# Attention and gate pipeline of the fused graph layer: software-pipeline stagger, fp32 row-sum and gate matmuls, first expert's split moved to GpSimd, padding-block writes moved

A Trainium2 kernel in raw Bass, reviewed for correctness before it was run.

## The reference

~~~python
import numpy as np
import jax
import jax.numpy as jnp
def _softmax(x, axis=-1):
    return jax.nn.softmax(x, axis=axis)
def _gelu(x):
    return jax.nn.gelu(x, approximate=True)
def _silu(x):
    return jax.nn.silu(x)
def _sigmoid(x):
    return jax.nn.sigmoid(x)
def _layernorm(x, axis=-1, eps=1e-05):
    m = jnp.mean(x, axis=axis, keepdims=True)
    v = jnp.var(x, axis=axis, keepdims=True)
    return (x - m) / jnp.sqrt(v + eps)
def _scatter_add(tgt, idx, src, axis=0):
    return tgt.at[idx].add(src)
def _segment_sum(src, seg, n):
    return jax.ops.segment_sum(src, seg, n)
kernel_name = 'mk_gps_d1_gnn_r8_dbdb60'
def setup_inputs(seed: int=0):
    np.random.seed(seed)
    _w = jnp.asarray
    def _rec_inputs():
        import jax
        import jax.numpy as jnp
        _gk = jax.random.key(seed)
        x = -6.415e-05 + 1 * jax.random.normal(jax.random.fold_in(_gk, 1), (1250, 1024), jnp.float32)
        src = jax.random.randint(jax.random.fold_in(_gk, 2), (20000,), 0, 1250, jnp.int32)
        dst = jnp.minimum((1250 * jax.random.uniform(jax.random.fold_in(_gk, 3), (20000,)) ** 2.0).astype(jnp.int32), 9999)
        _o = jnp.argsort(dst, stable=True)
        src = src[_o]
        dst = dst[_o]
        return (x, src, dst)
    x, src, dst = _rec_inputs()
    def _L0_gnn_setup():
        import jax, jax.numpy as jnp
        import numpy as np
        NEG_SLOPE = 0.1
        EPS = 1e-05
        key = jax.random.key(seed)
        k1, k2, k3, k4, k5 = jax.random.split(key, 5)
        N, E, DIN, DOUT = (1250, 20000, 1024, 1024)
        x = jax.random.normal(k1, (N, DIN), dtype=jnp.float32)
        W = jax.random.normal(k2, (DIN, DOUT), dtype=jnp.float32) * 0.02
        a = jax.random.normal(k3, (1, 2 * DOUT), dtype=jnp.float32) * 0.02
        src = jax.random.randint(k4, (E,), 0, N, dtype=jnp.int64)
        dst = jax.random.randint(k5, (E,), 0, N, dtype=jnp.int64)
        return {'x': x, 'W': W, 'a': a, 'src': src, 'dst': dst}
    _L0_gnn_all = _L0_gnn_setup()
    _L0_gnn_in = {k: v for k, v in _L0_gnn_all.items() if k in ('W', 'a')}
    del _L0_gnn_all
    def _L0_mix_setup():
        import jax, jax.numpy as jnp
        import numpy as np
        B, N, D = (4, 512, 1024)
        key = jax.random.key(seed)
        kx, kql, kqr, kk, kv = jax.random.split(key, 5)
        std = 1.0 / D
        return {'x': jax.random.normal(kx, (B, N, D), dtype=jnp.float32), 'w_query_left': jax.random.normal(kql, (D, D), dtype=jnp.float32) * std, 'w_query_right': jax.random.normal(kqr, (D, D), dtype=jnp.float32) * std, 'w_key': jax.random.normal(kk, (D, D), dtype=jnp.float32) * std, 'w_value': jax.random.normal(kv, (D, D), dtype=jnp.float32) * std}
    _L0_mix_all = _L0_mix_setup()
    _L0_mix_in = {k: v for k, v in _L0_mix_all.items() if k in ('w_query_left', 'w_query_right', 'w_key', 'w_value')}
    del _L0_mix_all
    def _L0_ffn_setup():
        import jax, jax.numpy as jnp
        import numpy as np
        B, S, D, E, K = (4, 256, 1024, 8, 2)
        EPS, W_THRES, TEMP = (0.0001, 0.1, 1.0)
        key = jax.random.key(seed)
        k1, k2, k3, k4, k5 = jax.random.split(key, 5)
        x = jax.random.normal(k1, (B, S, D), dtype=jnp.float32)
        gate_W = jax.random.normal(k2, (D, E), dtype=jnp.float32) * 0.02
        gate_b = jnp.zeros((E,), dtype=jnp.float32)
        expert_W = jax.random.normal(k3, (E, D, D), dtype=jnp.float32) * 0.02
        expert_b = jnp.zeros((E, D), dtype=jnp.float32)
        return {'x': x, 'gate_W': gate_W, 'gate_b': gate_b, 'expert_W': expert_W, 'expert_b': expert_b}
    _L0_ffn_all = _L0_ffn_setup()
    _L0_ffn_in = {k: v for k, v in _L0_ffn_all.items() if k in ('gate_W', 'gate_b', 'expert_W', 'expert_b')}
    del _L0_ffn_all
    return {'x': x, 'src': src, 'dst': dst, 'L0_gnn_W': _L0_gnn_in['W'], 'L0_gnn_a': _L0_gnn_in['a'], 'L0_mix_w_query_left': _L0_mix_in['w_query_left'], 'L0_mix_w_query_right': _L0_mix_in['w_query_right'], 'L0_mix_w_key': _L0_mix_in['w_key'], 'L0_mix_w_value': _L0_mix_in['w_value'], 'L0_ffn_gate_W': _L0_ffn_in['gate_W'], 'L0_ffn_gate_b': _L0_ffn_in['gate_b'], 'L0_ffn_expert_W': _L0_ffn_in['expert_W'], 'L0_ffn_expert_b': _L0_ffn_in['expert_b']}
def reference(x, src, dst, L0_gnn_W, L0_gnn_a, L0_mix_w_query_left, L0_mix_w_query_right, L0_mix_w_key, L0_mix_w_value, L0_ffn_gate_W, L0_ffn_gate_b, L0_ffn_expert_W, L0_ffn_expert_b):
    import jax
    import jax.numpy as jnp
    def _L0_gnn_ref(x, W, a, src, dst):
        import jax, jax.numpy as jnp
        import numpy as np
        NEG_SLOPE = 0.1
        EPS = 1e-05
        N = x.shape[0]
        d = W.shape[1]
        h = x @ W
        a_l, a_r = (a[0, :d], a[0, d:])
        al = h @ a_l
        ar = h @ a_r
        e = jnp.exp(-jax.nn.leaky_relu(al[src] + ar[dst], negative_slope=NEG_SLOPE))
        rowsum = jax.ops.segment_sum(e, src, num_segments=N)
        h_prime = jax.ops.segment_sum(e[:, None] * h[dst], src, num_segments=N)
        h_prime = h_prime / (rowsum[:, None] + EPS)
        return jax.nn.elu(h_prime)
    def _L0_mix_ref(x, w_query_left, w_query_right, w_key, w_value):
        import jax, jax.numpy as jnp
        import numpy as np
        B, N, D = (4, 512, 1024)
        query_left = jnp.einsum('bnd,de->bne', x, w_query_left)
        query_right = jnp.einsum('bnd,de->bne', x, w_query_right)
        key = jnp.einsum('bnd,de->bne', x, w_key)
        value = jnp.einsum('bnd,de->bne', x, w_value)
        query = query_left * query_right
        kv_attn = jnp.einsum('bnd,bne->bde', key, value)
        linear_attn = jnp.einsum('bnd,bde->bne', query, kv_attn)
        return linear_attn
    def _L0_ffn_ref(x, gate_W, gate_b, expert_W, expert_b):
        import jax, jax.numpy as jnp
        import numpy as np
        B, S, D, E, K = (4, 256, 1024, 8, 2)
        EPS, W_THRES, TEMP = (0.0001, 0.1, 1.0)
        scores = jnp.maximum((x @ gate_W + gate_b) / TEMP, EPS)
        p = jax.nn.softmax(scores, axis=-1)
        _, topk_idx = jax.lax.top_k(p, K)
        topk_mask = jax.nn.one_hot(topk_idx, E, dtype=p.dtype).sum(-2) > 0
        w = jnp.maximum(p, W_THRES)
        w_gather = jnp.take_along_axis(w, topk_idx, axis=-1)
        total = jax.lax.stop_gradient(w_gather.sum(-1, keepdims=True))
        w = w / total
        comb = jnp.where(topk_mask, w, jnp.zeros_like(w))
        y = jnp.einsum('bsd,edf->bsef', x, expert_W) + expert_b
        out = jnp.einsum('bsef,bse->bsf', y, comb) / K
        return out
    xn = _layernorm(x, axis=-1)
    x = x + _L0_gnn_ref(xn, L0_gnn_W, L0_gnn_a, src, dst) + _L0_mix_ref(xn[None], L0_mix_w_query_left, L0_mix_w_query_right, L0_mix_w_key, L0_mix_w_value)[0]
    x = x + _L0_ffn_ref(_layernorm(x, axis=-1)[None], L0_ffn_gate_W, L0_ffn_gate_b, L0_ffn_expert_W, L0_ffn_expert_b)[0]
    return x
_drawn_inputs = setup_inputs
def setup_inputs(seed=0):
    import zlib
    import numpy as np
    out = dict(_drawn_inputs(seed))
    spreads = {'L0_ffn_gate_b': (0.0, 0.592), 'L0_ffn_expert_b': (0.0, 0.8)}
    factors = {'L0_mix_w_query_left': 8.0,
     'L0_mix_w_query_right': 8.0,
     'L0_mix_w_key': 8.0,
     'L0_mix_w_value': 8.0,
     'L0_gnn_a': 8.0}
    for name, (base, spread) in spreads.items():
        noise = np.random.default_rng([zlib.crc32(name.encode()), seed]).standard_normal(out[name].shape)
        drawn = base * np.exp(spread * noise) if base else spread * noise
        out[name] = jnp.asarray(drawn.astype(out[name].dtype))
    for name, factor in factors.items():
        out[name] = (out[name] * factor).astype(out[name].dtype)
    return out
~~~

## The kernel before

This version passed the check below.

Parts that the change does not touch are left out, as marked.

~~~python
from contextlib import ExitStack
import concourse.bass as bass
from concourse import mybir
def gps_layer(nc, x, src, dst, gnn_W, gnn_a, w_ql, w_qr, w_key, w_value, gate_W, gate_b, expert_W, expert_b, out):
    f32, f32r = mybir.dt.float32, mybir.dt.float32r
    f16, i32, i16 = mybir.dt.float16, mybir.dt.int32, mybir.dt.int16
    ALU, ACT, AX = mybir.AluOpType, mybir.ActivationFunctionType, mybir.AxisListType
    P = 128
    N, D = x.shape
    E = src.shape[0]
    NE = expert_b.shape[0]
    NT = (N + P - 1) // P
    KB = D // P
    HALF = 512
    NH = D // HALF
    MB = HALF // P
    ROWS = [min(P, N - t * P) for t in range(NT)]
    EP = 125
    EC = E // EP
    assert EP * EC == E
    NB = 7
    CK = 4
    GE = CK * P
    NG = (E + NT * GE) // GE
    NG += NG % 2
    NC = NG * CK
    NW = (N + 3) // 4 * 4
    NEG_SLOPE, GNN_EPS, LN_EPS, GATE_EPS, W_THRES, TOPK = 0.1, 1e-5, 1e-5, 1e-4, 0.1, 2
    NBLK = (TOPK * N + NE * P) // P
    NSLOT = NBLK + 1
    F32_MAX = 3.4028234e38
    SCOLS = [(c, min(HALF, NW - c)) for c in range(0, NW, HALF)]
    base = (nc.sbuf_base + 31) // 32 * 32
    RING, BIG, ACC, RAW, QT, SMALL = 0, 16384, 36864, 47104, 49152, 52224
    ctx = ExitStack()
    with ctx:
        def at(name, word, shape, dt=f32):
            return nc.alloc_sbuf_tensor_at(name, shape, dt, offset=base + 4 * word)
        small_at = [SMALL]
        def small(name, shape, dt=f32):
            words = 1
            for s in shape[1:]:
# ... lines 43 to 47 left out
        def sem(name):
            return ctx.enter_context(nc.semaphore(name))
# ... lines 50 to 55 left out
        UPPER = [sum(KB - i for i in range(m)) * P for m in range(KB)]
        NUP = UPPER[-1] + P
        LOWER = {}
# ... lines 59 to 61 left out
        NLOW = len(LOWER) * P
# ... lines 63 to 104 left out
        HS = 8
        hot_r = at("hot_r", QT, [P, HS, P], f16)
        hot_c = at("hot_c", QT + 512, [P, HS, 2, NC], f16)
        QE = QT + 512 + HS * NC
# ... lines 109 to 116 left out
        att_lo = at("att_lo", ACC + 5120, [P, 2, NT, P], f32r)
        hp = at("hp", ACC + 7680, [P, 2, D])
        mix_in = at("mix_in", RAW, [P, 2, D])
        x_in = at("x_in", QT, [P, 2, D])
        hneg = at("hneg", QT + 2 * D, [P, D])
        xn2 = at("xn2", RING + 7680, [P, 2, D])
        xg_hi = at("xg_hi", RING + 9728, [P, KB, P], f32r)
        xg_lo = at("xg_lo", RING + 10752, [P, KB, P], f32r)
        gw = at("gw", RING + 11776, [P, KB, NE])
        gw_hi = at("gw_hi", RING + 11840, [P, KB, NE], f32r)
        gw_lo = at("gw_lo", RING + 11904, [P, KB, NE], f32r)
        e_hi = [at("e_hi0", RING, [P, KB, D], f32r), at("e_hi1", BIG, [P, KB, D], f32r)]
        e_lo = [at("e_lo0", RING + KB * D, [P, KB, D], f32r), at("e_lo1", BIG + KB * D, [P, KB, D], f32r)]
        e_raw = at("e_raw", BIG + 2 * KB * D, [P, KB, D])
        EX = BIG + 3 * KB * D
        gx = at("gx", EX, [P, D])
        lt_hi = at("lt_hi", EX + D, [P, KB, P], f32r)
# ... lines 134 to 139 left out
        G = RAW
# ... lines 141 to 174 left out
        tri2 = gate("tri2", [P, P])
        io16 = gate("io16", [P, P], f16)
        tok_r = gate("tok_r", [P, 2 * NT, P], f16)
        tok_c = gate("tok_c", [P, 2 * NT, NSLOT], f16)
        ident = small("ident", [P, P])
        ones = small("ones", [P, P])
        ones_r = small("ones_r", [P, 2], f32r)
        stats = small("stats", [P, 2, 6])
        mvx = small("mvx", [P, 2, 2])
        sdx = small("sdx", [P, 2])
        mv = small("mv", [P, 2])
        mean = small("mean", [P, NT])
        rstd = small("rstd", [P, NT])
# ... lines 188 to 204 left out
        ps = ctx.enter_context(nc.psum_tensor("ps", [P, 8, HALF], f32))
        kv_d = nc.dram_tensor("kv_d", (D, D), f32).ap()
        mix_d = nc.dram_tensor("mix_d", (N, D), f32).ap()
        x2_d = nc.dram_tensor("x2_d", (N, D), f32).ap()
        xn2_d = nc.dram_tensor("xn2_d", (N, D), f32).ap()
        y_d = nc.dram_tensor("y_d", ((NBLK + 1) * P, D), f32).ap()
        def half(w, h):
            return w.rearrange("(k p) n -> p k n", p=P)[:, :, h * HALF:(h + 1) * HALF]
        CH = [half(w_value, 0), half(w_key, 0), half(w_key, 1), half(w_value, 1), half(w_key, 0), half(w_key, 1),
              half(w_ql, 0), half(w_qr, 0), half(w_ql, 1), half(w_qr, 1), half(kv_d, 0), half(kv_d, 1),
              half(gnn_W, 0), half(gnn_W, 1)]
        C_KV, C_W, C_EXP = 10, 12, 14
        UNITS = 4
# ... lines 218 to 221 left out
        G_PIECES = []
# ... lines 223 to 229 left out
        LOW_KEYS = list(LOWER)
        LOW_BANKS = [LOW_KEYS[i:i + 4] for i in range(0, len(LOW_KEYS), 4)]
# ... lines 232 to 246 left out
        for t in range(NT + 3):
            if t < NT:
                gnn_job[t] = len(owner)
                owner.extend(["dve", "act", "act"])
            if 2 <= t < NT + 2:
                tr_job[t - 2] = len(owner)
                owner.extend(["dve"] * 2)
        def released(n):
            return (s_free_act if owner[n] == "act" else s_free_dve), owner[:n + 1].count(owner[n])
        def qt_job(t, i):
            return first["QTMIX"] + (0 if t == 0 else 4 * t - 2) + i
        def mix_job(t, h):
            return first["QTMIX"] + (4 + 4 * t if t < NT - 1 else 4 * NT - 2) + h
# ... lines 260 to 272 left out
        s_tri, s_tot, s_totp, s_pos = sem("s_tri"), sem("s_tot"), sem("s_totp"), sem("s_pos")
        s_ph, s_ph_used, s_tab_done, s_nodes = sem("s_ph"), sem("s_ph_used"), sem("s_tab_done"), sem("s_nodes")
        s_z, s_e, s_att, s_atthi, s_attlo = sem("s_z"), sem("s_e"), sem("s_att"), sem("s_atthi"), sem("s_attlo")
        s_mx = [sem(f"s_mx{i}") for i in range(2)]
        s_rsum, s_x2, s_xm = sem("s_rsum"), sem("s_x2"), sem("s_xm")
        s_x2s = [sem(f"s_x2s{i}") for i in range(2)]
        s_var, s_sd, s_gwhi, s_gwlo = sem("s_var"), sem("s_sd"), sem("s_gwhi"), sem("s_gwlo")
        s_xn2d = [sem(f"s_xn2d{i}") for i in range(2)]
        s_xg, s_gate_used, s_scores, s_gate, s_gexp = sem("s_xg"), sem("s_gate_used"), sem("s_scores"), sem("s_gate"), sem("s_gexp")
        s_tri2, s_gtot, s_gtotp, s_gpos, s_toks, s_tokp, s_route = (sem(n) for n in (
            "s_tri2", "s_gtot", "s_gtotp", "s_gpos", "s_toks", "s_tokp", "s_route"))
        s_er = [sem(f"s_er{k}") for k in range(KB)]
        s_bias = [sem(f"s_bias{i}") for i in range(2)]
# ... lines 286 to 300 left out
        GNN_END = gnn_job[NT - 1] + 3
# ... lines 302 to 307 left out
        def _(sp):
# ... lines 309 to 353 left out
            for t in range(NT + 1):
# ... lines 355 to 359 left out
                if t == 0:
                    sp.wait_ge(s_full, first["H1"] + NT)
                    sp.dma_start(gw[:, :, :], gate_W.rearrange("(k p) e -> p k e", p=P)).then_inc(s_gw, 16)
                    sp.dma_start(gb[:, :], gate_b.rearrange("(o e) -> o e", o=1).partition_broadcast(P)).then_inc(s_gw, 16)
                if t >= 1:
                    i = t - 1
                    sp.wait_ge(s_xn2, NT + i + 1)
                    sp.dma_start(xn2_d[i * P:i * P + ROWS[i], :], xn2[0:ROWS[i], i % 2, :]).then_inc(s_xn2d[i % 2], 16)
                    sp.dma_start(x2_d[i * P:i * P + ROWS[i], :], x_in[0:ROWS[i], i % 2, :]).then_inc(s_x2s[i % 2], 16)
            def load_expert(e):
                for k in range(KB):
                    if e >= 1:
                        sp.wait_ge(s_elo, KB * (e - 1) + k + 1)
                    sp.dma_start(e_raw[:, k, :], expert_W[e, k * P:(k + 1) * P, :]).then_inc(s_er[k], 16)
            def load_bias(e):
                sp.dma_start(bias[:, e % 2, :], expert_b[e:e + 1, :].partition_broadcast(P)).then_inc(s_bias[e % 2], 16)
# ... lines 376 to 378 left out
            load_bias(0)
            load_bias(1)
            load_expert(1)
            sp.sem_inc(s_ys, 16)
            sp.wait_ge(s_route, 1)
            first_block = [sp.value_load(bounds[0:1, e:e + 1], min_val=0, max_val=NBLK) for e in range(NE + 1)]
            for i in range(2):
                sp.wait_ge(s_xn2d[i], 16 * (NT // 2))
            with sp.Fori(first_block[NE], NBLK + 1) as i:
                sp.dma_start(y_d[bass.ds(i * P, P), :], xn2_d[0:P, :]).then_inc(s_rest, 16)
            for e in range(NE):
                if e + 2 < NE:
                    load_expert(e + 2)
                if 1 <= e < NE - 1:
                    load_bias(e + 1)
                with sp.Fori(first_block[e], first_block[e + 1]) as i:
                    sp.wait_ge(s_ye, i * 2 + 4)
                    sp.dma_start(y_d[bass.ds(i * P, P), :], y[:, :]).then_inc(s_ys, 16)
                    sp.sem_inc(s_rest, 16)
                if e == NE - 2:
                    for i in range(2):
                        sp.wait_ge(s_x2s[i], 16 * (NT // 2))
                    for t in range(NT):
                        sp.dma_start(x2[0:ROWS[t], t, :], x2_d[t * P:t * P + ROWS[t], :]).then_inc(s_x2r, 16)
            for t in range(NT):
                sp.wait_ge(s_finw, t + 1)
# ... lines 405 to 407 left out
        def _(pool):
            nc.gpsimd.memset(ident[:, :], 0.0).then_inc(s_pool, 1)
            nc.gpsimd.memset(ones[:, :], 1.0).then_inc(s_const, 1)
            pool.wait_ge(s_pool, 1)
            nc.gpsimd.affine_select(out=ident[:, :], in_=ident[:, :], compare_op=ALU.not_equal, fill=1.0,
                                    base=0, pattern=[[-1, P]], channel_multiplier=1).then_inc(s_const, 1)
            nc.gpsimd.iota(rank[:, :], [[-1, NE]], base=NE, channel_multiplier=0,
                           allow_small_or_imprecise_dtypes=True).then_inc(s_const, 1)
            nc.gpsimd.memset(tri[:, :], 0.0).then_inc(s_pool, 1)
            pool.wait_ge(s_pool, 2)
            nc.gpsimd.affine_select(out=tri[:, :], in_=tri[:, :], compare_op=ALU.is_ge, fill=1.0,
                                    base=0, pattern=[[-1, P]], channel_multiplier=1).then_inc(s_tri, 1)
            nc.gpsimd.iota(tiles10[:, :], [[1, NT]], base=0, channel_multiplier=0,
                           allow_small_or_imprecise_dtypes=True).then_inc(s_tri, 1)
            nc.gpsimd.iota(iota16[:, :], [[1, NC]], base=0, channel_multiplier=0,
                           allow_small_or_imprecise_dtypes=True).then_inc(s_tri, 1)
            pool.wait_ge(s_wlo, UNITS * C_EXP)
            nc.gpsimd.iota(nodes16[:, :], [[1, NT * P]], base=1, channel_multiplier=0,
                           allow_small_or_imprecise_dtypes=True)
            pool.wait_ge(s_diag, NT)
            nc.gpsimd.memset(zeros16[:, :], 0.0)
            nc.gpsimd.iota(iota128[:, :], [[1, P]], base=0, channel_multiplier=0,
                           allow_small_or_imprecise_dtypes=True).then_inc(s_nodes, 1)
            nc.gpsimd.memset(hexp[:, :], -0.5).then_inc(s_pool, 1)
            pool.wait_ge(s_pool, 3)
            for t in range(NT):
                pool.wait_ge(s_mx[t % 2], 32 * (t // 2 + 1))
                v = x_in[0:ROWS[t], t % 2, :]
                nc.gpsimd.tensor_tensor(v, v, mix_in[0:ROWS[t], t % 2, :], ALU.add).then_inc(s_xm, 1)
                pool.wait_ge(s_var, NT + t + 1)
                nc.gpsimd.tensor_tensor(nt2[:, :], mv[:, 1:2], hexp[:, :], ALU.pow).then_inc(s_sd, 1)
            pool.wait_ge(s_x2, NT)
            for i in range(2):
                pool.wait_ge(s_x2s[i], 16 * (NT // 2))
            nc.gpsimd.memset(tri2[:, :], 0.0).then_inc(s_pool, 1)
            pool.wait_ge(s_pool, 4)
            nc.gpsimd.affine_select(out=tri2[:, :], in_=tri2[:, :], compare_op=ALU.is_ge, fill=1.0,
                                    base=0, pattern=[[-1, P]], channel_multiplier=1).then_inc(s_tri2, 1)
            nc.gpsimd.iota(tok[:, :], [[P, NT]], base=0, channel_multiplier=1,
                           allow_small_or_imprecise_dtypes=True).then_inc(s_tri2, 1)
            nc.gpsimd.iota(io16[:, :], [[1, P]], base=0, channel_multiplier=0,
                           allow_small_or_imprecise_dtypes=True).then_inc(s_tri2, 1)
            pool.wait_ge(s_route, 1)
            for i in range(2):
                pool.wait_ge(s_xn2d[i], 16 * (NT // 2))
            n_blocks = pool.value_load(bounds[0:1, NE:NE + 1], min_val=NE, max_val=NBLK)
            def gather(i):
                nc.gpsimd.tensor_copy(tok_now[:, :], tok_of[:, bass.ds(i, 1)]).then_inc(s_tok, 1)
                pool.wait_ge(s_tok, i + 1)
                pool.sem_inc(s_tok_in, 1)
                nc.gpsimd.indirect_dma_start(out=gx[:, :], out_offset=None, in_=xn2_d,
                                             in_offset=bass.IndirectOffsetOnAxis(ap=tok_now[:, :], axis=0)).then_inc(s_gx, 16)
            gather(0)
            with pool.Fori(1, n_blocks + 1) as i:
                pool.wait_ge(s_tr, i * 2)
                gather(i)
            pool.wait_ge(s_ys, n_blocks * 16 + 16)
            pool.wait_ge(s_rest, (NBLK + 1) * 16)
            pool.wait_ge(s_mm, n_blocks * 3)
            pool.sem_inc(s_tok_in, 1)
            pool.wait_ge(s_elo, KB * NE)
            for t in range(NT):
                for c in range(2):
# ... lines 471 to 474 left out
        def _(act):
            def split_hi(u):
# ... lines 477 to 480 left out
                if c >= 2 and r == 0 and c in ring_free:
                    act.wait_ge(s_full, ring_free[c])
                nc.scalar.copy(w_hi[c % 2][:, 2 * r:2 * r + 2, :], w_raw[:, u % 2]).then_inc(s_whi, 1)
            def evac(n, dst_ap, rows=P, cols=HALF):
                act.wait_ge(s_full, n + 1)
                i = nc.scalar.copy(dst_ap, ps[0:rows, n % NB, 0:cols])
                if owner[n] == "act":
                    i.then_inc(s_free_act, 1)
                else:
                    i.then_inc(s_hi, 1)
            act.wait_ge(s_const, 3)
            nc.scalar.copy(ones_r[:, :], ones[:, 0:2])
            for t in range(NT + 1):
                if t < NT:
                    act.wait_ge(s_var, t + 1)
                    nc.scalar.activation(sdx[0:ROWS[t], t % 2:t % 2 + 1], mvx[0:ROWS[t], t % 2, 1:2], ACT.Sqrt).then_inc(s_sd, 1)
                if t >= 1:
                    act.wait_ge(s_xn, t)
                    nc.scalar.copy(xn_hi[0:ROWS[t - 1], t - 1, :], acc[0:ROWS[t - 1], t - 1, :]).then_inc(s_xhi, 1)
            u = 0
            for i, (m, lo, w) in enumerate(G_PIECES):
# ... lines 502 to 524 left out
            for t in range(NT):
                for g in range(2):
# ... lines 527 to 529 left out
                    nc.scalar.copy(xt_hi[:, MB * g:MB * g + MB, t * P:t * P + w],
                                   ps[:, n % NB, :].rearrange("p (b c) -> p b c", c=P)[:, :, 0:w]).then_inc(s_hi, 1)
            for h in range(NH):
                for t in range(NT):
# ... lines 534 to 542 left out
            for t in range(NT):
                for g in range(2):
# ... lines 545 to 549 left out
                    nc.scalar.copy(qt_hi[:, q % 3, :, 0:w],
                                   ps[:, n % NB, :].rearrange("p (b c) -> p b c", c=P)[:, :, 0:w]).then_inc(s_hi, 1)
                if t == 0:
                    for _ in range(UNITS):
# ... lines 554 to 568 left out
            for t in range(NT):
                act.wait_ge(s_free_act, released(first["H1"] + t)[1])
                nc.scalar.copy(h_hi[0:ROWS[t], t, :], acc[0:ROWS[t], t, :]).then_inc(s_hhi, 1)
            for t in range(NT):
                if t == NT - 1:
                    act.wait_ge(s_z, 1)
                    nc.scalar.activation(att[:, 0], att[:, 0], ACT.Exp, scale=-1.0).then_inc(s_e, 1)
                act.wait_ge(s_counted, t + 1)
                nc.scalar.copy(cnt[:, t, :], ps[:, 3 * (t % 2):3 * (t % 2) + 3, :].rearrange("p b c -> p (b c)")[:, 0:NW]).then_inc(s_cnt, 1)
            act.wait_ge(s_gw, 32)
            nc.scalar.copy(gw_hi[:, :, :], gw[:, :, :]).then_inc(s_gwhi, 1)
            for t in range(NT + 3):
                if t < NT:
                    act.wait_ge(s_att, t + 1)
                    if t >= 2:
                        act.wait_ge(s_full, gnn_job[t - 2] + 3)
                    nc.scalar.copy(att_hi[:, t % 2], att[:, t % 2]).then_inc(s_atthi, 1)
                if t + 1 < NT:
                    act.wait_ge(s_z, t + 2)
                    v = att[:, (t + 1) % 2]
                    nc.scalar.activation(v, v, ACT.Exp, scale=-1.0).then_inc(s_e, 1)
                if 1 <= t <= NT:
                    i = t - 1
                    w = ROWS[i]
                    act.wait_ge(s_rsum, i + 1)
                    if i >= 1:
                        act.wait_ge(s_x2, i)
                    for h in range(NH):
                        n = gnn_job[i] + 1 + h
                        act.wait_ge(s_full, n + 1)
                        c = slice(h * HALF, (h + 1) * HALF)
                        nc.scalar.activation(hneg[0:w, c], ps[0:w, n % NB, :], ACT.Exp, scale=rsum[0:w, i:i + 1])
                        nc.scalar.activation(hp[0:w, i % 2, c], ps[0:w, n % NB, :], ACT.Copy, bias=1.0,
                                             scale=rsum[0:w, i:i + 1]).then_inc(s_free_act, 1)
                if t >= 3:
                    i = t - 3
                    w = ROWS[i]
                    if i >= 1:
                        act.wait_ge(s_gate_used, i)
                    for g in range(2):
                        n = tr_job[i] + g
                        act.wait_ge(s_full, n + 1)
                        nc.scalar.copy(xg_hi[:, MB * g:MB * g + MB, 0:w],
                                       ps[:, n % NB, :].rearrange("p (b c) -> p b c", c=P)[:, :, 0:w]).then_inc(s_hi, 1)
            act.wait_ge(s_gate, 1)
            nc.scalar.activation(g_p[:, :, :], g_p[:, :, :], ACT.Exp).then_inc(s_gexp, 1)
            def expert_hi(e):
                for k in range(KB):
                    act.wait_ge(s_er[k], 16 * (e + 1))
                    nc.scalar.copy(e_hi[e % 2][:, k, :], e_raw[:, k, :]).then_inc(s_ehi, 1)
            def block_hi(i, g):
                act.wait_ge(s_tr, i * 2 + (g + 1))
                nc.scalar.copy(lt_hi[:, MB * g:MB * g + MB, :],
                               ps[:, 4 + g, :].rearrange("p (b c) -> p b c", c=P)).then_inc(s_lhi, 1)
            act.wait_ge(s_gate_used, NT)
            expert_hi(0)
            act.wait_ge(s_route, 1)
            first_block = [act.value_load(bounds[0:1, e:e + 1], min_val=0, max_val=NBLK) for e in range(NE + 1)]
            for g in range(2):
                block_hi(0, g)
            for e in range(NE):
                if e + 1 < NE:
                    if e >= 1:
                        act.wait_ge(s_mm, first_block[e] * 3)
                    expert_hi(e + 1)
                with act.Fori(first_block[e], first_block[e + 1]) as i:
# ... lines 635 to 639 left out
        def _(dve):
# ... lines 641 to 645 left out
            def split_lo(u):
                c, r = divmod(u, UNITS)
                dve.wait_ge(s_whi, u + 1)
                nc.vector.tensor_tensor(w_lo[c % 2][:, 2 * r:2 * r + 2, :], w_raw[:, u % 2],
                                        w_hi[c % 2][:, 2 * r:2 * r + 2, :].bitcast(f32), ALU.subtract).then_inc(s_wlo, 1)
            hi_count = [0]
            def evac_lo(n, dst_ap, src_ap, hi_ap):
                hi_count[0] += 1
                dve.wait_ge(s_hi, hi_count[0])
                nc.vector.tensor_tensor(dst_ap, src_ap, hi_ap.bitcast(f32), ALU.subtract).then_inc(s_free_dve, 1)
            def norm_stats(t):
                w, v = ROWS[t], mvx[0:ROWS[t], t % 2, :]
# ... lines 658 to 662 left out
                nc.vector.tensor_copy(mean[0:w, t:t + 1], v[:, 0:1])
                nc.vector.tensor_scalar(v[:, 1:2], v[:, 1:2], LN_EPS, None, ALU.add).then_inc(s_var, 1)
                dve.wait_ge(s_var, t + 1)
            def normalise(t):
                w = ROWS[t]
                dve.wait_ge(s_sd, t + 1)
                link(nc.vector.reciprocal(nt2[0:w, :], sdx[0:w, t % 2:t % 2 + 1]))
                link(nc.vector.scalar_tensor_tensor(nt1[0:w, :], nt2[0:w, :], nt2[0:w, :], mvx[0:w, t % 2, 1:2], ALU.mult, ALU.mult))
                link(nc.vector.tensor_scalar(nt1[0:w, :], nt1[0:w, :], -0.5, 1.5, ALU.mult, ALU.add))
                link(nc.vector.tensor_tensor(rstd[0:w, t:t + 1], nt1[0:w, :], nt2[0:w, :], ALU.mult))
                nc.vector.tensor_scalar(acc[0:w, t, :], acc[0:w, t, :], mean[0:w, t:t + 1], rstd[0:w, t:t + 1],
                                        ALU.subtract, ALU.mult).then_inc(s_xn, 1)
            norm_stats(0)
            for t in range(NT + 1):
# ... lines 677 to 680 left out
                if t >= 1:
                    w = ROWS[t - 1]
                    dve.wait_ge(s_xhi, t)
                    nc.vector.tensor_tensor(xn_lo[0:w, t - 1, :], acc[0:w, t - 1, :], xn_hi[0:w, t - 1, :].bitcast(f32),
                                            ALU.subtract).then_inc(s_xlo, 1)
            u = 0
            V = nc.vector
# ... lines 688 to 746 left out
            for h in range(NH):
# ... lines 748 to 755 left out
                for m in range(KB):
# ... lines 757 to 766 left out
                    if h == 1:
                        for t in ([m] if m < KB - 1 else range(m, NT)):
                            w = ROWS[t]
                            dve.wait_ge(s_x[t], 32)
                            nc.vector.tensor_scalar(acc[0:w, t, :], acc[0:w, t, :], mean[0:w, t:t + 1], rstd[0:w, t:t + 1],
                                                    ALU.subtract, ALU.mult).then_inc(s_xn2, 1)
            dve.wait_ge(s_ph_used, EC)
            V.tensor_copy(s_tab[:, :], ps[:, 7, 0:NC])
# ... lines 775 to 784 left out
            for h in range(NH):
# ... lines 786 to 789 left out
                for t in range(NT):
                    n, w = first[f"QR{h}"] + t, ROWS[t]
                    dve.wait_ge(s_free_act, released(first[f"QL{h}"] + t)[1])
                    dve.wait_ge(s_full, n + 1)
                    a = acc[0:w, t, h * HALF:(h + 1) * HALF]
# ... lines 795 to 826 left out
            for t in range(NT):
                w = ROWS[t]
                dve.wait_ge(s_free_act, released(first["H1"] + t)[1])
                for v, a in ((al, a_bc[0:w, 0:D]), (ar, a_bc[0:w, D:2 * D])):
                    link(nc.vector.tensor_tensor_reduce(out=a_junk[0:w, :], in0=acc[0:w, t, :], in1=a, scale=1.0, scalar=0.0,
                                                        op0=ALU.mult, op1=ALU.add, accum_out=v[0:w, t:t + 1]))
                nc.vector.tensor_scalar(diag[:, t, :], ident[:, :], al[:, t:t + 1], None, ALU.mult).then_inc(s_diag, 1)
            def scores(t):
                z = att[:, t % 2]
                if t == 0:
                    dve.wait_ge(s_free_act, released(first["AL"] + len(SCOLS) - 1)[1])
                if t >= 2:
                    dve.wait_ge(s_atthi, t - 1)
                    dve.wait_ge(s_attlo, t - 1)
                link(nc.vector.tensor_tensor(z, al_bc[:, t * P:(t + 1) * P].unsqueeze(1).to_broadcast([P, NT, P]),
                                             ar[:, :].unsqueeze(2).to_broadcast([P, NT, P]), ALU.add))
                nc.vector.scalar_tensor_tensor(z, z, NEG_SLOPE, z, ALU.mult, ALU.max).then_inc(s_z, 1)
            dve.wait_ge(s_nodes, 1)
            for t in range(NT):
                first_group, end = (dve.value_load(g_first[0:1, t + i:t + i + 1], min_val=i, max_val=NG) for i in range(2))
                with dve.Fori(first_group, end) as g:
# ... lines 848 to 853 left out
                dve.wait_ge(s_hhi, t + 1)
                nc.vector.tensor_tensor(h_lo[0:w, t, :], acc[0:w, t, :], h_hi[0:w, t, :].bitcast(f32),
                                        ALU.subtract).then_inc(s_hlo, 1)
                if t == NT - 2:
                    scores(0)
            dve.wait_ge(s_cnt, NT)
            for t in range(NT + 3):
                if t < NT:
                    w, z = ROWS[t], att[:, t % 2]
                    dve.wait_ge(s_e, t + 1)
                    nc.vector.scalar_tensor_tensor(z[:, :, 0:w], z[:, :, 0:w], F32_MAX, cnt[:, :, t * P:t * P + w],
                                                   ALU.min, ALU.mult).then_inc(s_att, 1)
                    if t + 1 < NT:
                        scores(t + 1)
                    dve.wait_ge(s_atthi, t + 1)
                    nc.vector.tensor_tensor(att_lo[:, t % 2], z, att_hi[:, t % 2].bitcast(f32), ALU.subtract).then_inc(s_attlo, 1)
                if t == 0:
                    dve.wait_ge(s_gwhi, 1)
                    nc.vector.tensor_tensor(gw_lo[:, :, :], gw[:, :, :], gw_hi[:, :, :].bitcast(f32), ALU.subtract).then_inc(s_gwlo, 1)
                if 1 <= t <= NT:
                    i = t - 1
                    w = ROWS[i]
                    n = gnn_job[i]
                    dve.wait_ge(s_full, n + 1)
                    rs = rsum[0:w, i:i + 1]
                    nc.vector.tensor_scalar(rs, ps[0:w, n % NB, 0:1], GNN_EPS, None, ALU.add).then_inc(s_free_dve, 1)
                    dve.wait_ge(s_free_dve, released(n)[1])
                    nc.vector.reciprocal(rs, rs).then_inc(s_rsum, 1)
                    hv = hp[0:w, i % 2, :]
                    dve.wait_ge(s_free_act, released(n + 2)[1])
                    link(nc.vector.scalar_tensor_tensor(hv, hneg[0:w, :], 1.0, hv, ALU.min, ALU.max))
                    dve.wait_ge(s_xm, i + 1)
# ... lines 886 to 891 left out
                    link(nc.vector.bn_aggr(mv[0:w, :], stats[0:w, :, :].rearrange("p a b -> p (a b)")))
                    nc.vector.tensor_scalar(mv[0:w, 1:2], mv[0:w, 1:2], LN_EPS, None, ALU.add).then_inc(s_var, 1)
                    dve.wait_ge(s_sd, NT + i + 1)
                    link(nc.vector.tensor_tensor(nt1[0:w, :], nt2[0:w, :], nt2[0:w, :], ALU.mult))
                    link(nc.vector.tensor_tensor(nt1[0:w, :], nt1[0:w, :], mv[0:w, 1:2], ALU.mult))
                    link(nc.vector.tensor_scalar(nt1[0:w, :], nt1[0:w, :], -0.5, 1.5, ALU.mult, ALU.add))
                    link(nc.vector.tensor_tensor(nt1[0:w, :], nt1[0:w, :], nt2[0:w, :], ALU.mult))
                    if i >= 2:
                        dve.wait_ge(s_full, tr_job[i - 2] + 2)
                        dve.wait_ge(s_xn2d[i % 2], 16 * (i // 2))
                    nc.vector.tensor_scalar(xn2[0:w, i % 2, :], x2v, mv[0:w, 0:1], nt1[0:w, :],
                                            ALU.subtract, ALU.mult).then_inc(s_xn2, 1)
                if t >= 3:
                    i = t - 3
                    w = ROWS[i]
                    for g in range(2):
                        n = tr_job[i] + g
                        evac_lo(n, xg_lo[:, MB * g:MB * g + MB, 0:w],
                                ps[:, n % NB, :].rearrange("p (b c) -> p b c", c=P)[:, :, 0:w],
                                xg_hi[:, MB * g:MB * g + MB, 0:w])
            dve.wait_ge(s_tri2, 3)
            link(V.memset(sc[:, :, :], 0.0))
            dve.wait_ge(s_gate_used, NT)
            gps = ps[:, 7, 0:NT * NE].rearrange("p (t e) -> p t e", e=NE)
            def over_experts(v):
                return v.unsqueeze(2).to_broadcast([P, NT, NE])
# ... lines 918 to 924 left out
            S = sc[:, :, :]
            link(V.tensor_tensor(S, S, over_tiles(gb[:, :]), ALU.add))
            link(V.tensor_scalar(S, S, GATE_EPS, None, ALU.max))
            link(V.tensor_reduce(g_m[:, :], S, AX.X, ALU.max))
            V.tensor_tensor(g_p[:, :, :], S, over_experts(g_m[:, :]), ALU.subtract).then_inc(s_gate, 1)
            def choose(pick, scores):
                link(V.tensor_tensor(g_key[:, :, :], scores, over_experts(g_m[:, :]), ALU.is_ge))
                link(V.tensor_tensor(g_key[:, :, :], g_key[:, :, :], over_tiles(rank[:, :]), ALU.mult))
# ... lines 933 to 946 left out
            link(V.tensor_copy(g_ends[:, 1:NE + 1], g_run[:, :, NT - 1]))
            V.tensor_tensor(g_tot[:, :], g_ends[:, 1:NE + 1], g_ends[:, 0:NE], ALU.subtract).then_inc(s_gtot, 1)
            dve.wait_ge(s_gtotp, 1)
            link(V.tensor_scalar(g_nbi[:, :], ps[:, 7, NE:2 * NE], float(P - 1), None, ALU.add))
# ... lines 951 to 976 left out
            dve.sem_inc(s_ye, 2)
            def expert_lo(e):
                for k in range(KB):
                    dve.wait_ge(s_ehi, KB * e + k + 1)
                    V.tensor_tensor(e_lo[e % 2][:, k, :], e_raw[:, k, :], e_hi[e % 2][:, k, :].bitcast(f32),
                                    ALU.subtract).then_inc(s_elo, 1)
            def block_lo(i, g):
                dve.wait_ge(s_lhi, i * 2 + (g + 1))
                V.tensor_tensor(lt_lo[:, MB * g:MB * g + MB, :], ps[:, 4 + g, :].rearrange("p (b c) -> p b c", c=P),
                                lt_hi[:, MB * g:MB * g + MB, :].bitcast(f32), ALU.subtract).then_inc(s_llo, 1)
            expert_lo(0)
            for g in range(2):
                block_lo(0, g)
            dve.wait_ge(s_gexp, 1)
            link(V.tensor_reduce(g_t[:, :], g_p[:, :, :], AX.X, ALU.add))
            link(V.reciprocal(g_t[:, :], g_t[:, :]))
            link(V.tensor_tensor(g_p[:, :, :], g_p[:, :, :], over_experts(g_t[:, :]), ALU.mult))
# ... lines 994 to 1022 left out
        def _(pe):
# ... lines 1024 to 1026 left out
            def chunk_ready(c):
                pe.wait_ge(s_wlo, UNITS * (c + 1))
            def three(o, lh, ll, rh, rl, k, last_k):
                nc.tensor.matmul(o, lh, rh, start=(k == 0), stop=False)
                nc.tensor.matmul(o, lh, rl, start=False, stop=False)
# ... lines 1032 to 1049 left out
            nc.tensor.matmul(ps[:, 7, 0:NT], tri[0:EP, :], tot[0:EP, :], start=True, stop=True)
            nc.tensor.matmul(ps[:, 7, NT:2 * NT], ones[0:EP, :], tot[0:EP, :], start=True, stop=True).then_inc(s_totp, 1)
            pe.wait_ge(s_const, 3)
            for i, keys in enumerate(LOW_BANKS):
# ... lines 1054 to 1182 left out
            for t in range(NT + 3):
                if t < NT:
                    w = ROWS[t]
                    pe.wait_ge(s_attlo, t + 1)
                    if t == 0:
                        pe.wait_ge(s_hlo, NT)
                    n = gnn_job[t]
                    bank_free(n)
                    for d in range(NT):
                        r = ROWS[d]
                        nc.tensor.matmul(ps[0:w, n % NB, 0:2], att_hi[0:r, t % 2, d, 0:w], ones_r[0:r, :], start=(d == 0), stop=False)
                        last = nc.tensor.matmul(ps[0:w, n % NB, 0:2], att_lo[0:r, t % 2, d, 0:w], ones_r[0:r, :], start=False, stop=(d == NT - 1))
                    last.then_inc(s_full, 1)
                    for h in range(NH):
                        n = gnn_job[t] + 1 + h
                        bank_free(n)
                        for d in range(NT):
                            r = ROWS[d]
                            last = three(ps[0:w, n % NB, :], att_hi[0:r, t % 2, d, 0:w], att_lo[0:r, t % 2, d, 0:w],
                                         h_hi[0:r, d, h * HALF:(h + 1) * HALF], h_lo[0:r, d, h * HALF:(h + 1) * HALF], d, NT - 1)
                        last.then_inc(s_full, 1)
                if t >= 3:
                    i = t - 3
                    w = ROWS[i]
                    if i == 0:
                        pe.wait_ge(s_gwlo, 1)
                        pe.wait_ge(s_tab_done, 1)
                    pe.wait_ge(*released(tr_job[i] + 1))
                    for k in range(KB):
                        last = three(ps[0:w, 7, i * NE:(i + 1) * NE], xg_hi[:, k, 0:w], xg_lo[:, k, 0:w],
                                     gw_hi[:, k, :], gw_lo[:, k, :], k, KB - 1)
                    last.then_inc(s_gate_used, 1)
                if 2 <= t < NT + 2:
                    i = t - 2
                    pe.wait_ge(s_xn2, NT + i + 1)
                    for g in range(2):
                        n = tr_job[i] + g
# ... lines 1220 to 1222 left out
            nc.tensor.matmul(ps[:, 7, 0:NE], tri2[:, :], g_tot[:, :], start=True, stop=True)
            nc.tensor.matmul(ps[:, 7, NE:2 * NE], ones[:, :], g_tot[:, :], start=True, stop=True).then_inc(s_gtotp, 1)
            for t in range(NT):
                pe.wait_ge(s_toks, t + 1)
# ... lines 1227 to 1239 left out
            for e in range(NE):
                pe.wait_ge(s_elo, KB * (e + 1))
                with pe.Fori(first_block[e], first_block[e + 1]) as i:
                    for g in range(2):
# ... lines 1244 to 1256 left out
_INS = ["x", "src", "dst", "L0_gnn_W", "L0_gnn_a", "L0_mix_w_query_left", "L0_mix_w_query_right", "L0_mix_w_key",
        "L0_mix_w_value", "L0_ffn_gate_W", "L0_ffn_gate_b", "L0_ffn_expert_W", "L0_ffn_expert_b"]
def kernel(**inputs):
# ... lines 1260 to 1264 left out
    for name in _INS:
        a = np.ascontiguousarray(inputs[name])
        arrays["in_" + name] = a
        args.append(nc.dram_tensor("in_" + name, a.shape, mybir.dt.from_np(a.dtype), kind="ExternalInput").ap())
    y = nc.dram_tensor("out_0", inputs["x"].shape, mybir.dt.float32, kind="ExternalOutput").ap()
# ... lines 1270 to 1273 left out
~~~

## The change

The change shortens the critical path of the graph-attention and gating phase. Each node tile's evacuation is delayed by one trip, so that ScalarE and VectorE prepare the next attention tile earlier. The row sum and gate scores use plain fp32 matmuls in place of hi/lo pairs, and ScalarE alone evacuates the transposed tokens into a double-buffered `xg`. GpSimd computes the low half of expert 0 while VectorE does the routing, and the writes to unused output blocks move behind expert 2.

~~~diff
--- before.py
+++ after.py
@@ -119,13 +119,10 @@
         mix_in = at("mix_in", RAW, [P, 2, D])
         x_in = at("x_in", QT, [P, 2, D])
         hneg = at("hneg", QT + 2 * D, [P, D])
         xn2 = at("xn2", RING + 7680, [P, 2, D])
-        xg_hi = at("xg_hi", RING + 9728, [P, KB, P], f32r)
-        xg_lo = at("xg_lo", RING + 10752, [P, KB, P], f32r)
+        xg = at("xg", RING + 9728, [P, 2, KB, P])
         gw = at("gw", RING + 11776, [P, KB, NE])
-        gw_hi = at("gw_hi", RING + 11840, [P, KB, NE], f32r)
-        gw_lo = at("gw_lo", RING + 11904, [P, KB, NE], f32r)
         e_hi = [at("e_hi0", RING, [P, KB, D], f32r), at("e_hi1", BIG, [P, KB, D], f32r)]
         e_lo = [at("e_lo0", RING + KB * D, [P, KB, D], f32r), at("e_lo1", BIG + KB * D, [P, KB, D], f32r)]
         e_raw = at("e_raw", BIG + 2 * KB * D, [P, KB, D])
         EX = BIG + 3 * KB * D
@@ -177,9 +174,8 @@
         tok_r = gate("tok_r", [P, 2 * NT, P], f16)
         tok_c = gate("tok_c", [P, 2 * NT, NSLOT], f16)
         ident = small("ident", [P, P])
         ones = small("ones", [P, P])
-        ones_r = small("ones_r", [P, 2], f32r)
         stats = small("stats", [P, 2, 6])
         mvx = small("mvx", [P, 2, 2])
         sdx = small("sdx", [P, 2])
         mv = small("mv", [P, 2])
@@ -249,9 +245,9 @@
                 gnn_job[t] = len(owner)
                 owner.extend(["dve", "act", "act"])
             if 2 <= t < NT + 2:
                 tr_job[t - 2] = len(owner)
-                owner.extend(["dve"] * 2)
+                owner.extend(["act"] * 2)
         def released(n):
             return (s_free_act if owner[n] == "act" else s_free_dve), owner[:n + 1].count(owner[n])
         def qt_job(t, i):
             return first["QTMIX"] + (0 if t == 0 else 4 * t - 2) + i
@@ -275,9 +271,9 @@
         s_z, s_e, s_att, s_atthi, s_attlo = sem("s_z"), sem("s_e"), sem("s_att"), sem("s_atthi"), sem("s_attlo")
         s_mx = [sem(f"s_mx{i}") for i in range(2)]
         s_rsum, s_x2, s_xm = sem("s_rsum"), sem("s_x2"), sem("s_xm")
         s_x2s = [sem(f"s_x2s{i}") for i in range(2)]
-        s_var, s_sd, s_gwhi, s_gwlo = sem("s_var"), sem("s_sd"), sem("s_gwhi"), sem("s_gwlo")
+        s_var, s_sd = sem("s_var"), sem("s_sd")
         s_xn2d = [sem(f"s_xn2d{i}") for i in range(2)]
         s_xg, s_gate_used, s_scores, s_gate, s_gexp = sem("s_xg"), sem("s_gate_used"), sem("s_scores"), sem("s_gate"), sem("s_gexp")
         s_tri2, s_gtot, s_gtotp, s_gpos, s_toks, s_tokp, s_route = (sem(n) for n in (
             "s_tri2", "s_gtot", "s_gtotp", "s_gpos", "s_toks", "s_tokp", "s_route"))
@@ -381,12 +377,8 @@
             load_expert(1)
             sp.sem_inc(s_ys, 16)
             sp.wait_ge(s_route, 1)
             first_block = [sp.value_load(bounds[0:1, e:e + 1], min_val=0, max_val=NBLK) for e in range(NE + 1)]
-            for i in range(2):
-                sp.wait_ge(s_xn2d[i], 16 * (NT // 2))
-            with sp.Fori(first_block[NE], NBLK + 1) as i:
-                sp.dma_start(y_d[bass.ds(i * P, P), :], xn2_d[0:P, :]).then_inc(s_rest, 16)
             for e in range(NE):
                 if e + 2 < NE:
                     load_expert(e + 2)
                 if 1 <= e < NE - 1:
@@ -394,8 +386,13 @@
                 with sp.Fori(first_block[e], first_block[e + 1]) as i:
                     sp.wait_ge(s_ye, i * 2 + 4)
                     sp.dma_start(y_d[bass.ds(i * P, P), :], y[:, :]).then_inc(s_ys, 16)
                     sp.sem_inc(s_rest, 16)
+                if e == 2:
+                    for i in range(2):
+                        sp.wait_ge(s_xn2d[i], 16 * (NT // 2))
+                    with sp.Fori(first_block[NE], NBLK + 1) as i:
+                        sp.dma_start(y_d[bass.ds(i * P, P), :], xn2_d[0:P, :]).then_inc(s_rest, 16)
                 if e == NE - 2:
                     for i in range(2):
                         sp.wait_ge(s_x2s[i], 16 * (NT // 2))
                     for t in range(NT):
@@ -446,8 +443,13 @@
             nc.gpsimd.iota(tok[:, :], [[P, NT]], base=0, channel_multiplier=1,
                            allow_small_or_imprecise_dtypes=True).then_inc(s_tri2, 1)
             nc.gpsimd.iota(io16[:, :], [[1, P]], base=0, channel_multiplier=0,
                            allow_small_or_imprecise_dtypes=True).then_inc(s_tri2, 1)
+            pool.wait_ge(s_gate_used, NT)
+            for k in range(KB):
+                pool.wait_ge(s_ehi, k + 1)
+                nc.gpsimd.tensor_tensor(e_lo[0][:, k, :], e_raw[:, k, :], e_hi[0][:, k, :].bitcast(f32),
+                                        ALU.subtract).then_inc(s_elo, 1)
             pool.wait_ge(s_route, 1)
             for i in range(2):
                 pool.wait_ge(s_xn2d[i], 16 * (NT // 2))
             n_blocks = pool.value_load(bounds[0:1, NE:NE + 1], min_val=NE, max_val=NBLK)
@@ -488,9 +490,8 @@
                     i.then_inc(s_free_act, 1)
                 else:
                     i.then_inc(s_hi, 1)
             act.wait_ge(s_const, 3)
-            nc.scalar.copy(ones_r[:, :], ones[:, 0:2])
             for t in range(NT + 1):
                 if t < NT:
                     act.wait_ge(s_var, t + 1)
                     nc.scalar.activation(sdx[0:ROWS[t], t % 2:t % 2 + 1], mvx[0:ROWS[t], t % 2, 1:2], ACT.Sqrt).then_inc(s_sd, 1)
@@ -574,22 +575,16 @@
                     act.wait_ge(s_z, 1)
                     nc.scalar.activation(att[:, 0], att[:, 0], ACT.Exp, scale=-1.0).then_inc(s_e, 1)
                 act.wait_ge(s_counted, t + 1)
                 nc.scalar.copy(cnt[:, t, :], ps[:, 3 * (t % 2):3 * (t % 2) + 3, :].rearrange("p b c -> p (b c)")[:, 0:NW]).then_inc(s_cnt, 1)
-            act.wait_ge(s_gw, 32)
-            nc.scalar.copy(gw_hi[:, :, :], gw[:, :, :]).then_inc(s_gwhi, 1)
-            for t in range(NT + 3):
+            for t in range(NT + 4):
                 if t < NT:
                     act.wait_ge(s_att, t + 1)
                     if t >= 2:
                         act.wait_ge(s_full, gnn_job[t - 2] + 3)
                     nc.scalar.copy(att_hi[:, t % 2], att[:, t % 2]).then_inc(s_atthi, 1)
-                if t + 1 < NT:
-                    act.wait_ge(s_z, t + 2)
-                    v = att[:, (t + 1) % 2]
-                    nc.scalar.activation(v, v, ACT.Exp, scale=-1.0).then_inc(s_e, 1)
-                if 1 <= t <= NT:
-                    i = t - 1
+                if 2 <= t < NT + 2:
+                    i = t - 2
                     w = ROWS[i]
                     act.wait_ge(s_rsum, i + 1)
                     if i >= 1:
                         act.wait_ge(s_x2, i)
@@ -599,20 +594,22 @@
                         c = slice(h * HALF, (h + 1) * HALF)
                         nc.scalar.activation(hneg[0:w, c], ps[0:w, n % NB, :], ACT.Exp, scale=rsum[0:w, i:i + 1])
                         nc.scalar.activation(hp[0:w, i % 2, c], ps[0:w, n % NB, :], ACT.Copy, bias=1.0,
                                              scale=rsum[0:w, i:i + 1]).then_inc(s_free_act, 1)
-                if t >= 3:
-                    i = t - 3
+                if t >= 4:
+                    i = t - 4
                     w = ROWS[i]
-                    if i >= 1:
-                        act.wait_ge(s_gate_used, i)
+                    if i >= 2:
+                        act.wait_ge(s_gate_used, i - 1)
                     for g in range(2):
                         n = tr_job[i] + g
                         act.wait_ge(s_full, n + 1)
-                        nc.scalar.copy(xg_hi[:, MB * g:MB * g + MB, 0:w],
-                                       ps[:, n % NB, :].rearrange("p (b c) -> p b c", c=P)[:, :, 0:w]).then_inc(s_hi, 1)
-            act.wait_ge(s_gate, 1)
-            nc.scalar.activation(g_p[:, :, :], g_p[:, :, :], ACT.Exp).then_inc(s_gexp, 1)
+                        nc.scalar.copy(xg[:, i % 2, MB * g:MB * g + MB, 0:w],
+                                       ps[:, n % NB, :].rearrange("p (b c) -> p b c", c=P)[:, :, 0:w]).then_inc(s_free_act, 1)
+                if t + 1 < NT:
+                    act.wait_ge(s_z, t + 2)
+                    v = att[:, (t + 1) % 2]
+                    nc.scalar.activation(v, v, ACT.Exp, scale=-1.0).then_inc(s_e, 1)
             def expert_hi(e):
                 for k in range(KB):
                     act.wait_ge(s_er[k], 16 * (e + 1))
                     nc.scalar.copy(e_hi[e % 2][:, k, :], e_raw[:, k, :]).then_inc(s_ehi, 1)
@@ -621,8 +618,10 @@
                 nc.scalar.copy(lt_hi[:, MB * g:MB * g + MB, :],
                                ps[:, 4 + g, :].rearrange("p (b c) -> p b c", c=P)).then_inc(s_lhi, 1)
             act.wait_ge(s_gate_used, NT)
             expert_hi(0)
+            act.wait_ge(s_gate, 1)
+            nc.scalar.activation(g_p[:, :, :], g_p[:, :, :], ACT.Exp).then_inc(s_gexp, 1)
             act.wait_ge(s_route, 1)
             first_block = [act.value_load(bounds[0:1, e:e + 1], min_val=0, max_val=NBLK) for e in range(NE + 1)]
             for g in range(2):
                 block_hi(0, g)
@@ -837,8 +836,9 @@
                     dve.wait_ge(s_free_act, released(first["AL"] + len(SCOLS) - 1)[1])
                 if t >= 2:
                     dve.wait_ge(s_atthi, t - 1)
                     dve.wait_ge(s_attlo, t - 1)
+                    dve.wait_ge(s_full, gnn_job[t - 2] + 1)
                 link(nc.vector.tensor_tensor(z, al_bc[:, t * P:(t + 1) * P].unsqueeze(1).to_broadcast([P, NT, P]),
                                              ar[:, :].unsqueeze(2).to_broadcast([P, NT, P]), ALU.add))
                 nc.vector.scalar_tensor_tensor(z, z, NEG_SLOPE, z, ALU.mult, ALU.max).then_inc(s_z, 1)
             dve.wait_ge(s_nodes, 1)
@@ -856,23 +856,23 @@
                                         ALU.subtract).then_inc(s_hlo, 1)
                 if t == NT - 2:
                     scores(0)
             dve.wait_ge(s_cnt, NT)
-            for t in range(NT + 3):
+            def weights(t):
+                w, z = ROWS[t], att[:, t % 2]
+                dve.wait_ge(s_e, t + 1)
+                nc.vector.scalar_tensor_tensor(z[:, :, 0:w], z[:, :, 0:w], F32_MAX, cnt[:, :, t * P:t * P + w],
+                                               ALU.min, ALU.mult).then_inc(s_att, 1)
+            weights(0)
+            for t in range(NT + 2):
                 if t < NT:
-                    w, z = ROWS[t], att[:, t % 2]
-                    dve.wait_ge(s_e, t + 1)
-                    nc.vector.scalar_tensor_tensor(z[:, :, 0:w], z[:, :, 0:w], F32_MAX, cnt[:, :, t * P:t * P + w],
-                                                   ALU.min, ALU.mult).then_inc(s_att, 1)
-                    if t + 1 < NT:
-                        scores(t + 1)
                     dve.wait_ge(s_atthi, t + 1)
-                    nc.vector.tensor_tensor(att_lo[:, t % 2], z, att_hi[:, t % 2].bitcast(f32), ALU.subtract).then_inc(s_attlo, 1)
+                    nc.vector.tensor_tensor(att_lo[:, t % 2], att[:, t % 2], att_hi[:, t % 2].bitcast(f32),
+                                            ALU.subtract).then_inc(s_attlo, 1)
                 if t == 0:
-                    dve.wait_ge(s_gwhi, 1)
-                    nc.vector.tensor_tensor(gw_lo[:, :, :], gw[:, :, :], gw_hi[:, :, :].bitcast(f32), ALU.subtract).then_inc(s_gwlo, 1)
-                if 1 <= t <= NT:
-                    i = t - 1
+                    scores(1)
+                if 2 <= t < NT + 2:
+                    i = t - 2
                     w = ROWS[i]
                     n = gnn_job[i]
                     dve.wait_ge(s_full, n + 1)
                     rs = rsum[0:w, i:i + 1]
@@ -900,16 +900,12 @@
                         dve.wait_ge(s_full, tr_job[i - 2] + 2)
                         dve.wait_ge(s_xn2d[i % 2], 16 * (i // 2))
                     nc.vector.tensor_scalar(xn2[0:w, i % 2, :], x2v, mv[0:w, 0:1], nt1[0:w, :],
                                             ALU.subtract, ALU.mult).then_inc(s_xn2, 1)
-                if t >= 3:
-                    i = t - 3
-                    w = ROWS[i]
-                    for g in range(2):
-                        n = tr_job[i] + g
-                        evac_lo(n, xg_lo[:, MB * g:MB * g + MB, 0:w],
-                                ps[:, n % NB, :].rearrange("p (b c) -> p b c", c=P)[:, :, 0:w],
-                                xg_hi[:, MB * g:MB * g + MB, 0:w])
+                if 1 <= t < NT - 1:
+                    scores(t + 1)
+                if t + 1 < NT:
+                    weights(t + 1)
             dve.wait_ge(s_tri2, 3)
             link(V.memset(sc[:, :, :], 0.0))
             dve.wait_ge(s_gate_used, NT)
             gps = ps[:, 7, 0:NT * NE].rearrange("p (t e) -> p t e", e=NE)
@@ -983,9 +979,8 @@
             def block_lo(i, g):
                 dve.wait_ge(s_lhi, i * 2 + (g + 1))
                 V.tensor_tensor(lt_lo[:, MB * g:MB * g + MB, :], ps[:, 4 + g, :].rearrange("p (b c) -> p b c", c=P),
                                 lt_hi[:, MB * g:MB * g + MB, :].bitcast(f32), ALU.subtract).then_inc(s_llo, 1)
-            expert_lo(0)
             for g in range(2):
                 block_lo(0, g)
             dve.wait_ge(s_gexp, 1)
             link(V.tensor_reduce(g_t[:, :], g_p[:, :, :], AX.X, ALU.add))
@@ -1189,10 +1184,9 @@
                     n = gnn_job[t]
                     bank_free(n)
                     for d in range(NT):
                         r = ROWS[d]
-                        nc.tensor.matmul(ps[0:w, n % NB, 0:2], att_hi[0:r, t % 2, d, 0:w], ones_r[0:r, :], start=(d == 0), stop=False)
-                        last = nc.tensor.matmul(ps[0:w, n % NB, 0:2], att_lo[0:r, t % 2, d, 0:w], ones_r[0:r, :], start=False, stop=(d == NT - 1))
+                        last = nc.tensor.matmul(ps[0:w, n % NB, 0:2], att[0:r, t % 2, d, 0:w], ones[0:r, 0:2], start=(d == 0), stop=(d == NT - 1))
                     last.then_inc(s_full, 1)
                     for h in range(NH):
                         n = gnn_job[t] + 1 + h
                         bank_free(n)
@@ -1204,14 +1198,14 @@
                 if t >= 3:
                     i = t - 3
                     w = ROWS[i]
                     if i == 0:
-                        pe.wait_ge(s_gwlo, 1)
+                        pe.wait_ge(s_gw, 32)
                         pe.wait_ge(s_tab_done, 1)
                     pe.wait_ge(*released(tr_job[i] + 1))
                     for k in range(KB):
-                        last = three(ps[0:w, 7, i * NE:(i + 1) * NE], xg_hi[:, k, 0:w], xg_lo[:, k, 0:w],
-                                     gw_hi[:, k, :], gw_lo[:, k, :], k, KB - 1)
+                        last = nc.tensor.matmul(ps[0:w, 7, i * NE:(i + 1) * NE], xg[:, i % 2, k, 0:w], gw[:, k, :],
+                                                start=(k == 0), stop=(k == KB - 1))
                     last.then_inc(s_gate_used, 1)
                 if 2 <= t < NT + 2:
                     i = t - 2
                     pe.wait_ge(s_xn2, NT + i + 1)
~~~

## The check

The check is the build for the chip, then a run in the instruction-level simulator with its race detector on. The run must end, and the outputs must be finite and agree with the reference within bounds. The ways it can end:

A. it passes
B. a data race: two accesses to the same memory (SBUF, PSUM or DRAM) that nothing orders, a PSUM bank conflict among them
C. a semaphore race: a wait that different increments can meet, or an increment or clear that is not ordered with a wait and can change what the wait sees
D. deadlock or hang: instructions wait on each other for ever, whether the build finds the cycle, the simulator stops, or the run times out
E. NaN or inf turns up in an output or on the way
F. wrong values: finite, but they differ from the reference by more than the check allows
G. a read of memory that was never written or still holds another tile's data, or an access out of bounds
H. the build refuses the kernel: no space, an operand or instruction that the hardware rules do not allow, or a check of the builder such as low-precision accumulation
I. the chip stops the program with an error

## The review, before the run

**PSUM release order.** `owner` now runs gnn0, gnn1, gnn2, tr0, gnn3, tr1, …, gnn9, tr7, tr8, tr9.
- ScalarE releases gnn(t-2), then tr(t-4), in each trip, which is the same order. The `released(n)` counts on `s_free_act` therefore hold.
- VectorE releases only the row-sum jobs, in order. The `s_hi` increments and the `evac_lo` calls for these jobs leave together.

**Deadlock.** For t≥4, seven banks make gnn(t)'s three jobs wait for tr(t-4)[0], tr(t-4)[1] and gnn(t-1)[0].
- The first two are released in ScalarE trip t, and up to that release the trip needs PE only through trip t-2.
- The third is released in VectorE trip t+1. That trip needs `s_atthi` t+2, and so `s_full` for gnn(t-1), which is already done.
- tr(t-2) needs gnn(t-1)[1] and [2], released in ScalarE trip t+1.
- Gate t-3 needs tr(t-3), also ScalarE trip t+1. That copy waits only for gates through t-5.
- VectorE trip t waits for ScalarE's gnn(t-2) evacuation before `scores(t + 1)`. The Exp now sits at the end of ScalarE's trip, so there is no cycle.
- The ends match: ScalarE runs 14 trips, PE 13, VectorE 12. `scores` and `weights` each run for 0 to 9.

**`att`.** PE now reads it directly for the row sum. `scores(t)` rewrites the slot only after `s_atthi`, `s_attlo` and the new `dve.wait_ge(s_full, gnn_job[t - 2] + 1)`. The Exp follows through `s_z`. The later `e_raw` load over this address range follows SP's `s_xn2` waits, which come after the last GNN job.

**`xg`.** Two slots of 1024 words at RING+9728 end exactly at `gw` (11776). A write for tile i waits `s_gate_used, i - 1`, so gate i-2 has finished. PE waits for both copies through `released(tr_job[i] + 1)`. Only columns `0:w` are written and read.

**`gw` and `gb`.** PE takes `s_gw, 32` itself. VectorE reads `gb` after `s_gate_used, NT`, so it inherits that order.

**`s_elo` has two producers.** GpSimd makes increments 1–8 and VectorE 9–64.
- VectorE's ninth needs `s_ehi` ≥ 9, and ScalarE reaches `expert_hi(1)` only after `block_hi(0, g)`.
- `block_hi` needs `s_tr`, which needs `gather(0)`. GpSimd issues that gather after all eight subtractions, and its `s_tok` wait follows their in-order completion.
- No wait for 1–8 can therefore be met by VectorE. The final `KB * NE` total still adds up.

**Least trusted: `e_lo[0]` on GpSimd.** Its words 8192–16384 cover part of `xn2`, all of `xg`, and `gw`.
- `s_gate_used, NT` closes the PE readers, and through them ScalarE's `xg` writes and VectorE's `xn2` writes.
- The DMAs from `xn2` to `xn2_d` are not awaited explicitly here. GpSimd does hold `s_x2s` and `s_ehi`, the latter implying `s_er`. The passing version's VectorE write rested on the same evidence.
- ScalarE's `e_hi[0]` no longer sits behind `s_gate`. Its words 0–8192 overlap only the earlier ring data and part of `xn2`. The readers other than that DMA precede `s_gate_used`, and `s_er` is still awaited.
- An f32r output from a GpSimd subtraction is new in the visible code. All operands are SBUF and nothing shown forbids it.

**Padding blocks.** SP still waits `s_xn2d` before reading `xn2_d`. Expert blocks plus padding give `NBLK + 1` increments of 16 on `s_rest`. Only GpSimd's final wait uses that total, and the target rows are disjoint from expert blocks.

**Numerics.** fp32 operands replace hi/lo products for the row sum and gate, so precision should not fall. Each accumulation group starts at its first matmul and closes before the next opens in its bank.

Chances: A 82%, B 6%, C 2%, D 3%, E 1%, F 2%, G 1%, H 3%, I 0%.

Forecast: A

## The result

The version passed the check.

## Which parts matter

Each of these was run through the same check:

- the change without its part at lines 279 to 398 (from `s_var, s_sd, s_gwhi, s_gwlo = sem("s_var"), sem("s_sd"), sem("s_gwhi")`) of the kernel before: passed the check

## Why

The version passed the check as a whole. A second run left out the part at lines 279 to 398: the dropped `s_gwhi` and `s_gwlo` names and the move of the padding copies on the SP queue. It passed too, so either place for those copies passes this check and the rest does not rest on the move. The other parts were not run apart, and every slip below is not run.

**Rewriting `att`.** PE now reads `att` itself for the row sum, a reader that `s_atthi` and `s_attlo` do not cover. The new line in `scores`, `dve.wait_ge(s_full, gnn_job[t - 2] + 1)`, makes VectorE wait for that row sum before it reuses the slot. Nothing else printed before that write covers this reader: the loop's own `s_full` and `s_free_act` waits concern one tile earlier. Without the line, VectorE could overwrite weights that PE is still streaming.

**Order inside ScalarE's trip.** In trips 2 to 8, VectorE first waits for ScalarE's evacuation of tile t-2, with `dve.wait_ge(s_free_act, released(n + 2)[1])`, and only later calls `scores(t + 1)`. ScalarE evacuates first and then waits `s_z, t + 2` for the Exp, so the two agree.

Had the Exp stayed before the evacuation, ScalarE in trip 2 would stop at `s_z` 4. The holder is `scores(3)` at the end of VectorE's trip 2. VectorE would already stand at its earlier wait for tile 0's evacuation, which ScalarE reaches only after the Exp. Neither could move.

**Bank release counts.** `released(n)` counts owners in job order, so ScalarE must free jobs in that order. The list interleaves gnn(t-2), tr(t-4), gnn(t-1), tr(t-3). ScalarE now does `i = t - 2` and then `i = t - 4`, the same order. Delaying the GNN part but leaving the transposes at t-3 would free tr(t-3) before gnn(t-1). The counts would then name the wrong bank, and PE could overwrite one not yet read. The trip total `NT + 4` gives the last transposed tile its copy.

**`xg`.** With two slots, the copy of tile i needs gate i-2 done. That is count i-1, as in `act.wait_ge(s_gate_used, i - 1)` under `if i >= 2`. PE reads after `released(tr_job[i] + 1)`, which covers both halves. With one count less this wait alone would not cover gate i-2.

**`s_elo` with two producers.** Counts 1 to 8 come from GpSimd and 9 to 64 from VectorE. VectorE's ninth needs `s_ehi` 9. ScalarE reaches that after `block_hi(0, g)`, which waits `s_tr`. Those transposes, whose PE lines are left out, work on the rows of `gather(0)`, which GpSimd issues after its eight subtractions and a wait on `s_tok`. A wait for 1 to 8 therefore cannot be met by VectorE. A second expert split reachable without the gather could have mixed the two sources.

**Padding copies.** Each expert block and each padding block adds 16 to `s_rest`, `NBLK + 1` times in all, wherever the loop stands. In the printed lines only GpSimd's `pool.wait_ge(s_rest, (NBLK + 1) * 16)` reads that total.

**Numerics.** Row sum and gate use unsplit fp32 operands, with one start and one stop per group. Agreement within the check's bounds is shown by the run; the size of the error is not.

**Not settled by the printed lines.** `e_lo[0]` starts at word 8192, and `xn2` fills words 7680 to 9728. GpSimd's write comes before its own `s_xn2d` wait. No printed line waits on `s_xn2d` for the last `xn2_d` stores by then. The first `load_expert(0)` call lies in left-out lines. The clean race check says the order holds there, not where it comes from.

## On a chip

The pass says nothing about whether the change is faster on a chip. "GPSIMD Engine Reference" in the Trainium skill gives two-input elementwise work there about half VectorE's speed, and the two engines share an SBUF port pair, so the moved subtraction may cost more than it saves. How the chip rounds the fp32 row-sum and gate products is also open; nothing shown measures it.

## The review in hindsight

The forecast was right. The deciding step was to list the jobs in `owner` order and take seven back: gnn(t) waits for tr(t-4) and gnn(t-1)[0], and tr(t-2) waits for gnn(t-1)[1] and [2]. Setting this against the new trip offsets closed both the bank counts and the deadlock. The `s_elo` argument, tracing VectorE's ninth increment back through `gather(0)`, was also what that place needed.

One step is given without its reason. For the stores from `xn2` to `xn2_d`, the review leans on `s_x2s` and on `s_ehi` "implying `s_er`". `s_x2s` counts the stores to `x2_d`, which SP issues right behind them on its queue. `s_er` shows that SP issued the expert load after those stores. "The passing version's VectorE write rested on the same evidence" was likewise assumed, since much of VectorE's path before that write is left out. The review did mark this as the least trusted place and kept some chance for a race, so the forecast did not lean on it alone.

It also stated correctly, in two sentences, why the new place of `Exp` on ScalarE leaves no cycle.

## What to carry to other kernels

When a software pipeline is shifted by a trip, write out the release order of each engine against the job list that the semaphore counts are taken from, and check that waits inside a trip stand after the work the other engine needs first. When an engine starts reading a buffer directly, look for a new wait before the next write to that slot. When two engines add to one semaphore and a wait counts only the first one's increments, show that the second's cannot meet it. To rely on a DMA's completion, look for a wait on its own semaphore at the full count, as "DMA: Bandwidth & Descriptors" in the Trainium skill states; a later transfer's count does not prove it where that transfer runs on fewer SDMA engines.
